# A change to a kernel

A Trainium2 kernel in raw Bass. Each change is traced through the code before it is run; then its result is given, and at the end why.

## The inputs

The reference program's inputs, by name, type and shape:

~~~text
x: float32 [8, 256, 128]
cond_64: float32 [8, 64]
mask_BxS_bf1: bool [8, 256]
L0_cond_g_norm: float32 [128]
L0_cond_Wq: float32 [128, 1024]
L0_cond_Wkv: float32 [128, 128]
L0_cond_q_scale: float32 [64]
L0_cond_k_scale: float32 [64]
L0_cond_null_attn_bias: float32 [16]
L0_cond_w0: float32 [1, 128]
L0_cond_b0: float32 [128]
L0_cond_g0: float32 [128]
L0_cond_w1: float32 [128, 128]
L0_cond_b1: float32 [128]
L0_cond_g1: float32 [128]
L0_cond_w2: float32 [128, 16]
L0_cond_b2: float32 [16]
L0_cond_Wout: float32 [1024, 128]
L0_cond_g_out: float32 [128]
L0_ffn_clip_x: float32 [1]
L0_ffn_clip_down: float32 [1]
L0_ffn_w_gate: float32 [352, 128]
L0_ffn_w_up: float32 [352, 128]
L0_ffn_w_down: float32 [128, 352]
~~~

## The kernel

This version passes the check below. Parts that the changes do not touch are left out, as marked.

~~~python
from contextlib import ExitStack
import concourse.bass as bass
from concourse import mybir
F32 = mybir.dt.float32
F32R = mybir.dt.float32r
BF16 = mybir.dt.bfloat16
I8 = mybir.dt.int8
I32 = mybir.dt.int32
U8 = mybir.dt.uint8
U16 = mybir.dt.uint16
ALU = mybir.AluOpType
ACT = mybir.ActivationFunctionType
AX = mybir.AxisListType
P = 128
B, N, C = 8, 256, 128
H, D = 16, 64
HP = H // 2
I = 352
IT = -(-I // P)
IL = I - (IT - 1) * P
SCALE = 8.0
EPS = 1e-5
QMAX = 127.0
ALL_KEYS = 0x0101
NEG = -1.0e38
KEYS1 = N + 2
KEYS0 = P + 2
KEYS = KEYS1 + KEYS0
BW = N + 1
TABW = N + P - 1
L_EXP, L_RECIP, L_NORM, L_TRANS, L_EVAC, L_VAL, L_OUT = 1, 2, 2, 5, 6, 8, 9
Q_FIRST = 4
Q_SQUARE, Q_POWER, Q_NORMALISE, Q_TRANS, Q_SPLIT = 1, 2, 3, 4, 5
NULLS = [(par, at, w) for par in range(2) for at, w in ((0, 1), (KEYS1 - 1, 2), (KEYS - 1, 1))]
FLUSH = 16
class Step:
    def __init__(self, b, parity, h, kind="loop"):
        self.b, self.parity, self.h, self.kind = b, parity, h, kind
        self.live = kind != "flush"
        self.next = (b + 1, 1 - parity) if kind in ("loop", "first") else None
        self.prev = (b - 1, 1 - parity) if kind != "first" else None
    def head(self, lag):
        h = self.h - lag
        if h >= 0:
            return (self.b * H + h, self.parity, h) if self.live else None
        return ((self.b - 1) * H + h + H, 1 - self.parity, h + H) if self.kind != "first" else None
    def quarter(self, lag):
        h = self.h - lag - Q_FIRST
        if h % 4 or not (self.next if h >= 0 else self.kind in ("loop", "last")):
            return None
        n, parity = self.next if h >= 0 else (self.b, self.parity)
        q = h % H // 4
        return 4 * n + q, q, parity
    def pair(self, lag):
        h = self.h - lag
        return self.b * HP + h // 2 if h >= 0 else (self.b - 1) * HP + (h + H) // 2
def held(eng, sem, value, passed):
    eng.wait_ge(sem, value)
    eng.sem_inc(passed, 1)
def over_batches(eng, step):
    for h in range(H):
        step(Step(0, 0, h, "first"))
    with eng.Fori(0, (B - 2) // 2) as i:
        for h in range(H):
            step(Step(2 * i + 1, 1, h))
        for h in range(H):
            step(Step(2 * i + 2, 0, h))
    for h in range(H):
        step(Step(B - 1, 1, h, "last"))
    for h in range(FLUSH):
        step(Step(B, 0, h, "flush"))
def build(nc, x, cond, mask, g_norm, Wq, Wkv, q_scale, k_scale, null_bias, w0, b0, g0, w1, b1, g1, w2, b2,
          Wout, g_out, clip_x, clip_down, w_gate, w_up, w_down, out):
    table_dram = nc.dram_tensor("relative_table", [H, TABW], F32, kind="Internal")
    with ExitStack() as ctx:
        def sb(name, shape, dt=F32):
            return ctx.enter_context(nc.sbuf_tensor(name, shape, dt))
        def sem(name):
            return ctx.enter_context(nc.semaphore(name))
# ... lines 80 to 88 left out
        X = sb("X", [P, 2 * B, C])
# ... lines 90 to 92 left out
        wkv = sb("wkv", [P, 2 * D])
        wout = sb("wout", [P, HP, C])
        gout = sb("gout", [P, 1])
        condk = sb("condk", [P, D])
# ... lines 97 to 99 left out
        vcol = sb("vcol", [P, 1])
        vnull = sb("vnull", [P, HP, H])
        unull = sb("unull", [H, C])
        nb = sb("nb", [P, H])
# ... lines 104 to 146 left out
        qn = sb("qn", [P, 8, D])
        qTh = [sb(f"qTh{i}", [P, HP, N], F32R) for i in range(2)]
        qTl = [sb(f"qTl{i}", [P, HP, N], F32R) for i in range(2)]
        score = sb("score", [P, 4, KEYS])
        negmax = sb("negmax", [P, 2, H, 2])
        rowsum = sb("rowsum", [P, 2, H, 2])
        rrow = sb("rrow", [P, 2, H, 2])
        pT = sb("pT", [P, 4, 3 * P])
        oT = sb("oT", [P, 2, HP, N])
        pnT = sb("pnT", [H, N])
        ost = sb("ost", [P, 2, 6])
# ... lines 158 to 183 left out
        bank = [ctx.enter_context(nc.psum_tensor(f"bank{i}", [P, 512], F32)) for i in range(8)]
        score_ps, trans_ps = bank[0:2], bank[2:4]
        val_ps, q_ps, qT_ps, misc = bank[4], bank[5], bank[6], bank[7]
        def y_out(s, t):
            return q_ps[:, 0:P] if t and s.kind == "flush" else misc[:, t * P:t * P + P]
        def null_out(s):
            return qT_ps[0:H, 0:N] if s.kind == "flush" else misc[0:H, N:2 * N]
        gate_ps, up_ps, down_ps = bank[0:3], bank[3:6], bank[6:8]
        q_ps0 = [bank[i] for i in (5, 2, 3, 4)]
# ... lines 193 to 201 left out
        null_v, null_p, null_t, null_a = sem("null_v"), sem("null_p"), sem("null_t"), sem("null_a")
        w_v, w_p, w_t, w_a, ffn_w = sem("w_v"), sem("w_p"), sem("w_t"), sem("w_a"), sem("ffn_w")
        x_stat, x_aggr, x_eps, x_rstd, x_norm = (sem(n) for n in ("x_stat", "x_aggr", "x_eps", "x_rstd", "x_norm"))
        xT_done, xT_ready, xT_low, kv_done, kv_ready = (sem(n) for n in (
# ... lines 206 to 213 left out
        s_done, scored, exped, inverted, normed = (sem(n) for n in (
            "s_done", "scored", "exped", "inverted", "normed"))
        pT_done, pT_ready, o_done, oT_ready = (sem(n) for n in ("pT_done", "pT_ready", "o_done", "oT_ready"))
        n_done, n_ready, y_done, y_stat, y_aggr, y_eps, y_rstd, y_norm, yT_done, yT_ready, y_max = (sem(n) for n in (
            "n_done", "n_ready", "y_done", "y_stat", "y_aggr", "y_eps", "y_rstd", "y_norm", "yT_done", "yT_ready",
            "y_max"))
        f_v, f_p, f_a, xq_ready, gu_done, gate_ready, h_ready, hmax_ready, hq_ready, down_done, res_ready = (
            sem(n) for n in ("f_v", "f_p", "f_a", "xq_ready", "gu_done", "gate_ready", "h_ready", "hmax_ready",
                             "hq_ready", "down_done", "res_ready"))
# ... lines 223 to 227 left out
        def row(v):
            return v.partition_broadcast(P)
        def col(v):
            return v.rearrange("(p a) -> p a", a=1)
# ... lines 232 to 264 left out
        def _(pool):
# ... lines 266 to 276 left out
            def power(src, dst, n, width, before, clamped, done, eps):
                before()
                if eps:
                    pool.tensor_scalar(src, src, EPS, 1.0, ALU.add, ALU.mult).then_inc(clamped, 1)
                else:
                    pool.tensor_scalar(src, src, 1e-24, None, ALU.max).then_inc(clamped, 1)
                pool.wait_ge(clamped, n + 1)
                pool.tensor_tensor(dst, src, neghalf[:, 0:width], ALU.pow).then_inc(done, 1)
            def x_power(n):
                power(mv[:, :, 1], rstd[:, :], n, 2, lambda: held(pool, x_aggr, 2 * (n + 1), pool_passed), x_eps, x_rstd, True)
            def k_power(n):
                power(kn2[:, :], rk[:, :], n, 2, lambda: held(pool, k_n2, 2 * (n + 1), pool_passed), k_clamp, k_rk, False)
            def q_power(c, q):
                power(qn2[:, q, :], rq[:, q, :], c, 8, lambda: held(pool, q_n2, c + 1, pool_passed), q_clamp, q_rq, False)
            def y_power(m):
                power(omv[:, :, 1], ors[:, :], m, 2, lambda: held(pool, y_aggr, 2 * (m + 1), pool_passed), y_eps, y_rstd, True)
            def mlp_power(layer):
                pool.wait_ge(mlp_v, 3 + 4 * layer)
                power(mmv[:, :, 1], mrs[:, :], 2 * layer, 2, lambda: None, mlp_p, mlp_p, True)
# ... lines 296 to 307 left out
            def step(s):
                if s.next and s.h == 5:
                    k_power(s.next[0])
                if quarter := s.quarter(Q_POWER):
                    c, q, _ = quarter
                    q_power(c, q)
                if head := s.head(L_NORM):
                    g, par, h = head
                    held(pool, inverted, g + 1, pool_passed)
                    for t, cols in ((1, slice(0, N + 1)), (0, slice(KEYS1, KEYS1 + P + 1))):
                        pool.tensor_scalar(prob[:, par, h, cols], prob[:, par, h, cols], rrow[:, par, h, t:t + 1],
                                           1.0, ALU.mult, ALU.mult).then_inc(normed, 1)
                if s.kind == "last" and s.h == 10:
                    pool.wait_ge(n_done, s.b)
                    pool.memset(wrow[:, 0:2, IT - 1, :], 0.0).then_inc(w_pad, 1)
                    pool.memset(wrow[:, 2, IT - 1, IL:P], 0.0).then_inc(w_pad, 1)
                if s.next and s.h == 0:
                    x_power(s.next[0])
                if s.prev and s.h == 12:
                    y_power(s.prev[0])
            over_batches(pool, step)
            def over_partitions(k):
                pool.wait_ge(f_v, 1 + 4 * k)
                pool.partition_all_reduce(gmax[:, k:k + 1], amax[:, k:k + 1], P,
                                          bass.bass_isa.ReduceOp.absmax).then_inc(f_p, 1)
            over_partitions(0)
            for k in range(4):
                pool.wait_ge(last_ready, 2 * (k + 1))
                pool.tensor_tensor(hT[:, IT - 1, 512 * k:512 * k + 512], last_gate[:, k % 2, :], last_up[:, k % 2, :],
                                   ALU.mult).then_inc(last_done, 1)
            over_partitions(1)
            for k in range(3):
                pool.wait_ge(scaled, k + 1)
                pool.tensor_tensor(res[:, 4 * k:4 * k + 4, :], res[:, 4 * k:4 * k + 4, :], X[:, 4 * k:4 * k + 4, :],
                                   ALU.add).then_inc(res_ready, 1)
        @block.scalar
        def _(act):
            for dst, src in ((w0b[:, :], row(w0[0])), (b0b[:, :], row(b0)), (g0b[:, :], row(g0))):
                act.dma_start(dst, src).then_inc(ld_mlp0, 16)
            act.dma_start(w1s[:, :], w1).then_inc(ld_w1, 16)
            def xT_evac(n, par):
                act.wait_ge(xT_done, n + 1)
                act.copy(xTh[par][:, :], misc[:, 0:N]).then_inc(xT_ready, 1)
                act.copy(xTr[:, :], misc[:, 0:N][:, ::-1]).then_inc(xT_ready, 1)
            def kv_evac(n):
                act.wait_ge(kv_done, n + 1)
                act.copy(kv[:, :, :], misc[:, N:2 * N].rearrange("p (t c) -> p t c", t=2)).then_inc(kv_ready, 1)
            def v_copy(n, par):
                if not isinstance(n, int) or n > 1:
                    act.wait_ge(o_done, HP * (n - 1))
                act.wait_ge(kv_ready, n + 1)
                act.copy(val[par][:, :, :], kv[:, :, D:2 * D]).then_inc(v_ready, 1)
            def kT_evac_hi(n, par):
                act.wait_ge(kT_done, n + 1)
                keysT = misc[:, :].rearrange("p (a k) -> p a k", a=2)
                act.copy(kTh[par][:, :, 1:N + 1], keysT).then_inc(kT_hi, 1)
                act.copy(kTh[par][:, :, KEYS1 + 1:KEYS1 + P + 1], keysT[:, :, P:N]).then_inc(kT_hi, 1)
            def q_square(c, ps):
                act.wait_ge(q_done, c + 1)
                act.wait_ge(q_n2, c) if not isinstance(c, int) or c > 0 else None
                act.activation(sq[:, :, :], ps[:, :].rearrange("p (h d) -> p h d", d=D), ACT.Square).then_inc(q_sq, 1)
            def qT_evac_hi(c, q, par):
                act.wait_ge(qT_done, c + 1)
                act.copy(qTh[par][:, 4 * (q // 2):4 * (q // 2) + 4, P * (q % 2):P * (q % 2) + P],
                         qT_ps[:, :].rearrange("p (k i) -> p k i", k=4)).then_inc(qT_hi, 1)
            def mlp_silu(layer, meanwhile):
                act.wait_ge(mlp_v, 5 + 4 * layer)
                act.activation(hid[:, :, :], hidn[:, :, :], ACT.Silu).then_inc(mlp_a, 1)
                meanwhile()
                act.wait_ge(mlp_t, 2 * layer + 1)
                act.copy(hidT[:, :], bank[0][:, 0:N]).then_inc(mlp_a, 1)
            act.wait_ge(consts, 2)
            act.activation(table_load[:, 0:1], neghalf[:, 0:1], ACT.Silu)
            mlp_silu(0, lambda: None)
            act.wait_ge(proj_ready, 2)
            act.copy(wqh[:, :], wq[:, :]).then_inc(wq_high, 1)
            xT_evac(0, 0)
            kv_evac(0)
            mlp_silu(1, lambda: q_square(0, q_ps0[0]))
            act.activation(table_load[:, 1:2], neghalf[:, 0:1], ACT.Exp)
            act.wait_ge(null_t, 1)
            for par, at, w in NULLS:
                act.copy(kTh[par][:, :, at:at + w],
                         misc[:, 0:2 * P].rearrange("p (a k) -> p a k", a=2)[:, :, 0:w]).then_inc(null_a, 1)
            q_square(1, q_ps0[1])
            kT_evac_hi(0, 0)
            v_copy(0, 0)
            for q in range(2):
                qT_evac_hi(q, q, 0)
                q_square(q + 2, q_ps0[q + 2])
            def ffn_weights(h):
                if h in (3, 4, 5):
                    k = h - 3
                    act.wait_ge(w_t, k + 1)
                    act.copy(wT[:, k, :, :], score_ps[k % 2][:, 0:IT * P].rearrange("p (t c) -> p t c", t=IT))\
                       .then_inc(w_a, 1)
                if h == 6:
                    act.wait_ge(w_t, 4)
                    act.copy(sdrow[:, :], score_ps[1][:, 0:C]).then_inc(w_a, 1)
            def step(s):
                if head := s.head(L_EVAC):
                    g, par, h = head
                    act.wait_ge(pT_done, g + 1)
                    pair = s.pair(L_EVAC)
                    if not isinstance(pair, int) or pair > 1:
                        act.wait_ge(o_done, pair - 1)
                    act.copy(pT[:, h % 4, :], trans_ps[h % 2][:, 0:3 * P]).then_inc(pT_ready, 1)
                if s.next:
                    n, par = s.next
                    if s.h == 3:
                        xT_evac(n, par)
                    if s.h == 4:
                        kv_evac(n)
                    if s.h == 8:
                        kT_evac_hi(n, par)
                    if s.h == 10:
                        v_copy(n, par)
                if quarter := s.quarter(Q_SQUARE):
                    q_square(quarter[0], q_ps)
                if quarter := s.quarter(Q_SPLIT):
                    qT_evac_hi(*quarter)
                if s.kind == "first":
                    if s.h in (2, 4):
                        q = 1 + s.h // 2
                        qT_evac_hi(q, q, 0)
                    if s.h == 14:
                        act.wait_ge(unull_done, 1)
                        act.copy(unull[:, :], misc[0:H, 0:C]).then_inc(unull_ready, 1)
                    if s.h == 15:
                        act.wait_ge(ld_misc, 16 * 5)
                        act.activation(sig[:, :], clips[:, :], ACT.Exp, scale=-1.0).then_inc(sig_exp, 1)
                if s.kind == "flush":
                    ffn_weights(s.h)
                if s.prev and s.h == 10:
                    m, _ = s.prev
                    act.wait_ge(n_done, m + 1)
                    act.copy(pnT[:, :], null_out(s)).then_inc(n_ready, 1)
                if head := s.head(L_EXP):
                    g, par, h = head
                    for t, cols in ((1, slice(0, N + 1)), (0, slice(KEYS1, KEYS1 + P + 1))):
                        act.wait_ge(scored, 2 * g + (1 if t else 2))
                        act.activation(prob[:, par, h, cols], score[:, h % 4, cols], ACT.Exp, scale=-1.0,
                                       bias=negmax[:, par, h, t:t + 1],
                                       accum_out=rowsum[:, par, h, t:t + 1]).then_inc(exped, 1)
            over_batches(act, step)
            act.activation(table_load[:, 2:3], neghalf[:, 0:1], ACT.Silu)
            for k in range(4):
                for f in range(IT):
                    n = k * (IT - 1) + f
                    act.wait_ge(gu_done, k * IT + f + 1)
                    if k + f == 0:
                        act.wait_ge(f_v, 4)
                    if f < IT - 1:
                        if n > 1:
                            act.wait_ge(h_ready, n - 1)
                        act.activation(gate[:, n % 2, :], gate_ps[f][:, :], ACT.Silu,
                                       scale=sgu[:, 0, f:f + 1]).then_inc(gate_ready, 1)
                    else:
                        if k > 1:
                            act.wait_ge(last_done, k - 1)
                        if k < 2:
# ... lines 469 to 480 left out
        def _(pe):
            def xT_make(n):
                pe.wait_ge(x_norm, 2 * (n + 1))
                for t in range(2):
                    last = pe.transpose(misc[:, t * P:t * P + P], xn[:, t, :], ident[:, :])
                last.then_inc(xT_done, 1)
            def kv_make(n):
                pe.wait_ge(xT_ready, 2 * (n + 1))
                for t in range(2):
                    last = pe.matmul(misc[:, N + t * P:N + t * P + P], xTr[:, t * P:t * P + P], wkv[:, :],
                                     start=True, stop=True)
                last.then_inc(kv_done, 1)
            def kT_make(n):
                pe.wait_ge(kz_ready, n + 1)
                for a in range(2):
                    for t in range(2):
                        last = pe.transpose(misc[:, a * N + t * P:a * N + t * P + P], kz[:, t, a * P:a * P + P],
                                            ident[:, :])
                last.then_inc(kT_done, 1)
            def q_make(c, q, par, ps):
                if not isinstance(c, int) or c >= 4:
                    pe.wait_ge(q_norm, c)
                for xx, ww in ((xTh, wqh), (xTh, wql), (xTl, wqh)):
                    last = pe.matmul(ps[:, :], xx[par][:, P * (q % 2):P * (q % 2) + P],
                                     ww[:, 512 * (q // 2):512 * (q // 2) + 512], start=xx is xTh and ww is wqh,
                                     stop=xx is xTl)
                last.then_inc(q_done, 1)
            def qT_make(c):
                pe.wait_ge(q_norm, c + 1)
                if not isinstance(c, int) or c > 0:
                    pe.wait_ge(qT_lo, c)
                for k in range(4):
                    last = pe.transpose(qT_ps[:, k * P:k * P + P], qn[:, 2 * k:2 * k + 2, :].rearrange("p a d -> p (a d)"),
                                        ident[:, :])
                last.then_inc(qT_done, 1)
            def mlp_turn(layer):
                pe.wait_ge(mlp_a, 2 * layer + 1)
                for t in range(2):
                    last = pe.transpose(bank[0][:, t * P:t * P + P], hid[:, t, :], ident[:, :])
                last.then_inc(mlp_t, 1)
                pe.wait_ge(mlp_a, 2 * layer + 2)
            pe.wait_ge(consts, 3)
            pe.wait_ge(ld_w1, 16)
            mlp_turn(0)
            for t in range(2):
                last = pe.matmul(bank[1][:, t * P:t * P + P], hidT[:, t * P:t * P + P], w1s[:, :], start=True, stop=True)
            last.then_inc(mlp_t, 1)
            xT_make(0)
            pe.wait_ge(proj_ready, 1)
            kv_make(0)
            pe.wait_ge(wq_low, 1)
            pe.wait_ge(xT_low, 1)
            q_make(0, 0, 0, q_ps0[0])
            pe.wait_ge(kv_ready, 1)
            pe.wait_ge(null_v, 2)
            for a in range(2):
                last = pe.transpose(misc[:, a * P:a * P + P], kz[:, 0, a * P:a * P + P], ident[:, :])
            last.then_inc(null_t, 1)
            mlp_turn(1)
            pe.wait_ge(ld_mlp, 16 * 4)
            pe.matmul(bank[1][0:H, 0:N], w2s[:, :], hidT[:, :], start=True, stop=True).then_inc(mlp_t, 1)
            q_make(1, 1, 0, q_ps0[1])
            pe.wait_ge(null_v, 2 + len(NULLS))
            kT_make(0)
            q_make(2, 2, 0, q_ps0[2])
            qT_make(0)
            q_make(3, 3, 0, q_ps0[3])
            pe.wait_ge(mask_ready, 1)
            least = pe.value_load(mask_min[:, :])
            qT_make(1)
            pe.wait_ge(mlp_v, 11)
            def ffn_weights(h):
                if h in (2, 3, 4):
                    k = h - 2
                    pe.wait_ge(w_v, 5 + k)
                    pe.wait_ge(scored, 2 * B * H)
                    if k > 1:
                        pe.wait_ge(w_a, k - 1)
                    for t in range(IT):
                        last = pe.matmul(score_ps[k % 2][:, t * P:t * P + P], wintb[:, k, t, :], identb[:, :],
                                         start=True, stop=True)
                    last.then_inc(w_t, 1)
                if h == 5:
                    pe.wait_ge(w_a, 2)
                    pe.wait_ge(w_v, 8)
                    pe.matmul(score_ps[1][:, 0:C], wrow[:, 2, 0, :], ident[:, :], start=True, stop=True).then_inc(w_t, 1)
            def null_output():
                pe.wait_ge(kT_lo, 4)
                pe.wait_ge(vnull_ready, 2)
                pe.wait_ge(ld_wout, 16)
                for k in range(HP):
                    last = pe.matmul(misc[0:H, 0:C], vnull[:, k, :], wout[:, k, :], start=k == 0, stop=k == HP - 1)
                last.then_inc(unull_done, 1)
            def step(s, masked):
                if s.live:
                    g = s.b * H + s.h
                    ps = score_ps[s.h % 2]
                    k, a = s.h // 2, s.h % 2
                    if s.h == 0:
                        pe.wait_ge(kT_lo, 2 * (s.b + 1))
                        pe.wait_ge(qT_lo, 4 * s.b + 2)
                    if s.h == HP:
                        pe.wait_ge(qT_lo, 4 * s.b + 4)
                    if not isinstance(g, int) or g > 1:
                        pe.wait_ge(scored, 2 * g - 2)
                    if masked:
                        pe.matmul(ps[:, 0:KEYS], ones_row[:, :], mrow[:, s.b, :], start=True, stop=True)
                    for t, c0, c1 in ((1, 0, KEYS1), (0, KEYS1, KEYS)):
                        for qq, kk in ((qTh, kTh), (qTh, kTl), (qTl, kTh)):
                            last = pe.matmul(ps[:, c0:c1], qq[s.parity][:, k, t * P:t * P + P],
                                             kk[s.parity][:, a, c0:c1], start=not masked and qq is qTh and kk is kTh,
                                             stop=qq is qTl,
                                             skip_group_check=True)
                    last.then_inc(s_done, 1)
                if s.next and s.h == 3:
                    n, _ = s.next
                    if not isinstance(n, int):
                        pe.wait_ge(yT_ready, n - 1)
                    xT_make(n)
                if s.prev and s.h == 15:
                    pe.wait_ge(y_norm, 2 * (s.prev[0] + 1))
                    for t in range(2):
                        last = pe.transpose(misc[:, t * P:t * P + P], yn[:, t, :], ident[:, :])
                    last.then_inc(yT_done, 1)
                if head := s.head(L_TRANS):
                    g, par, h = head
                    pe.wait_ge(normed, 2 * g + 2)
                    if not isinstance(g, int) or g > 1:
                        pe.wait_ge(pT_ready, g - 1)
                    for k, c0 in enumerate((KEYS1 + 1, P + 1, 1)):
                        last = pe.transpose(trans_ps[h % 2][:, k * P:k * P + P], prob[:, par, h, c0:c0 + P], ident[:, :])
                    last.then_inc(pT_done, 1)
                if s.h % 2 and (head := s.head(L_VAL)):
                    g, par, h = head
                    pe.wait_ge(pT_ready, g + 1)
                    if h == 1:
                        pe.wait_ge(v_ready, (s.b if s.h >= L_VAL else s.b - 1) + 1)
                    pair = s.pair(L_VAL)
                    if not isinstance(pair, int) or pair > 0:
                        pe.wait_ge(oT_ready, pair)
                    for blk, c0, c1, i0 in ((1, 0, N, 0), (0, N, N + P, P)):
                        for a in range(2):
                            last = pe.matmul(val_ps[a * D:a * D + D, i0:N], val[par][:, blk, :],
                                             pT[:, (h - 1 + a) % 4, c0:c1], start=blk == 1, stop=blk == 0,
                                             skip_group_check=True)
                    last.then_inc(o_done, 1)
                if s.kind == "first":
                    if s.h in (1, 3):
                        qT_make(2 + s.h // 2)
                    if s.h == 12:
                        null_output()
                    if s.h == 15:
                        pe.wait_ge(unull_ready, 1)
                if s.kind == "flush":
                    ffn_weights(s.h)
                if s.next:
                    n, par = s.next
                    if s.h == 3:
                        kv_make(n)
                    if s.h == 7:
                        kT_make(n)
                if quarter := s.quarter(0):
                    if quarter[1] == 0:
                        pe.wait_ge(xT_low, s.next[0] + 1)
                    q_make(*quarter, q_ps)
                if quarter := s.quarter(Q_TRANS):
                    qT_make(quarter[0])
                if s.prev:
                    m, par = s.prev
                    def y_products(t, pairs):
                        for k in pairs:
                            pe.matmul(y_out(s, t), oT[:, par, k, t * P:t * P + P], wout[:, k, :],
                                      start=k == 0, stop=False, skip_group_check=True)
                    def y_null(t):
                        pe.matmul(y_out(s, t), pnT[:, t * P:t * P + P], unull[:, :], start=False, stop=True,
                                  skip_group_check=True).then_inc(y_done, 1)
                    if s.h == 9:
                        if s.next:
                            pe.wait_ge(kT_lo, 2 * (s.b + 2))
                        elif s.live:
                            pe.wait_ge(yT_ready, m + 1)
                        for t, at in ((0, KEYS1), (1, 0)):
                            last = pe.transpose(null_out(s)[:, t * P:t * P + P], prob[:, par, :, at], ident[:, :])
                        last.then_inc(n_done, 1)
                    if s.live and s.h in (10, 11):
                        t = s.h - 10
                        if t == 0:
                            pe.wait_ge(n_ready, m + 1)
                            pe.wait_ge(oT_ready, HP * (m + 1))
                        y_products(t, range(HP))
                        y_null(t)
                    if not s.live and s.h in (1, 3, 5, 7, 9):
                        if s.h == 1:
                            pe.wait_ge(yT_ready, m + 1)
                        k = (s.h + 5) // 2
                        pe.wait_ge(oT_ready, HP * m + k + 1)
                        for t in range(2):
                            y_products(t, range(k + 1) if s.h == 1 else (k,))
                    if not s.live and s.h == 10:
                        pe.wait_ge(n_ready, m + 1)
                        y_null(0)
                        y_null(1)
            with pe.If(least != ALL_KEYS):
                pe.wait_ge(mask_ready, 4)
                over_batches(pe, lambda s: step(s, True))
            with pe.Else():
                over_batches(pe, lambda s: step(s, False))
            for k in range(4):
                pe.wait_ge(xq_ready, k + 1)
                for f in range(IT):
                    n = k * IT + f
                    if k and f == IT - 1:
                        pe.wait_ge(last_ready, 2 * k)
                    elif k:
                        pe.wait_ge(h_ready, (k - 1) * (IT - 1) + f + 1)
                    pe.matmul(gate_ps[f][:, :], wT[:, 0, f, :], xqb[:, 512 * k:512 * k + 512], start=True, stop=True)
                    pe.matmul(up_ps[f][:, :], wT[:, 1, f, :], xqb[:, 512 * k:512 * k + 512],
                              start=True, stop=True).then_inc(gu_done, 1)
            for k in range(4):
                pe.wait_ge(hq_ready, IT * (k + 1))
                if k > 1:
                    pe.wait_ge(scaled, k - 1)
                for j in range(4):
                    i0 = (4 * k + j) * P
                    for f in range(IT):
                        last = pe.matmul(down_ps[k % 2][:, j * P:j * P + P], hqb[:, f, i0:i0 + P], wT[:, 2, f, :],
                                         start=f == 0, stop=f == IT - 1)
                last.then_inc(down_done, 1)
        @block.vector
        def _(dve):
            def x_stats(n):
                for t in range(2):
                    dve.bn_stats(stat[:, t, :], X[:, 2 * n + t, :]).then_inc(x_stat, 1)
                held(dve, x_stat, 2 * (n + 1), dve_passed)
                for t in range(2):
                    dve.bn_aggr(mv[:, t, :], stat[:, t, :]).then_inc(x_aggr, 1)
            def x_normalise(n):
                dve.wait_ge(x_rstd, n + 1)
                dve.wait_ge(x_aggr, 2 * (n + 1))
                for t in range(2):
                    dve.tensor_scalar(xn[:, t, :], X[:, 2 * n + t, :], mv[:, t, 0:1], rstd[:, t:t + 1],
                                      ALU.subtract, ALU.mult).then_inc(x_norm, 1)
            def xT_split_low(n, par):
                dve.wait_ge(xT_ready, 2 * (n + 1))
                dve.tensor_tensor(xTl[par][:, :], xTr[:, ::-1], xTh[par][:, :].bitcast(F32),
                                  ALU.subtract).then_inc(xT_low, 1)
            def k_norm2(n):
                dve.wait_ge(kv_ready, n + 1)
                for t in range(2):
                    dve.tensor_tensor_reduce(ksq[:, t, :], kv[:, t, 0:D], kv[:, t, 0:D], 1.0, 0.0,
                                             ALU.mult, ALU.add, kn2[:, t:t + 1]).then_inc(k_n2, 1)
            def k_scale_out(src, t):
                dst = kz[:, t, :].rearrange("p (a r) -> p a r", r=D)[:, 0::3, :]
                return dve.scalar_tensor_tensor(dst, src.unsqueeze(1).broadcast_to([P, 2, D]), rk[:, t:t + 1],
                                                qks[:, :].unsqueeze(1).broadcast_to([P, 2, D]), ALU.mult, ALU.mult)
            def k_normalise(n):
                dve.wait_ge(k_rk, n + 1)
                for t in range(2):
                    last = k_scale_out(kv[:, t, 0:D], t)
                last.then_inc(kz_ready, 1)
            def kT_evac_lo(n, par):
                dve.wait_ge(kT_hi, 2 * (n + 1))
                keysT = misc[:, :].rearrange("p (a k) -> p a k", a=2)
                for c0, k0, w in ((1, 0, N), (KEYS1 + 1, P, P)):
                    dve.tensor_tensor(kTl[par][:, :, c0:c0 + w], keysT[:, :, k0:k0 + w],
                                      kTh[par][:, :, c0:c0 + w].bitcast(F32), ALU.subtract).then_inc(kT_lo, 1)
            def q_norm2(c, q):
                dve.wait_ge(q_sq, c + 1)
                dve.tensor_reduce(qn2[:, q, :], sq[:, :, :], AX.X, ALU.add).then_inc(q_n2, 1)
            def q_normalise(c, q, ps):
                dve.wait_ge(q_rq, c + 1)
                if not isinstance(c, int) or c > 0:
                    dve.wait_ge(qT_done, c)
                dve.tensor_tensor(qn[:, :, :], ps[:, :].rearrange("p (h d) -> p h d", d=D),
                                  rq[:, q, :].unsqueeze(2).broadcast_to([P, 8, D]), ALU.mult).then_inc(q_norm, 1)
            def qT_evac_lo(c, q, par):
                dve.wait_ge(qT_hi, c + 1)
                dst = (slice(None), slice(4 * (q // 2), 4 * (q // 2) + 4), slice(P * (q % 2), P * (q % 2) + P))
                dve.tensor_tensor(qTl[par][dst], qT_ps[:, :].rearrange("p (k i) -> p k i", k=4),
                                  qTh[par][dst].bitcast(F32), ALU.subtract).then_inc(qT_lo, 1)
# ... lines 761 to 786 left out
            def mask_least():
                dve.wait_ge(ld_rows, 16 * 2)
                dve.tensor_reduce(mask_min[:, :], mask_u[:, :].bitcast(U16), AX.X, ALU.min).then_inc(mask_ready, 1)
# ... lines 790 to 802 left out
            def q_operands():
                dve.wait_ge(wq_high, 1)
                dve.tensor_tensor(wql[:, :], wq[:, :], wqh[:, :].bitcast(F32), ALU.subtract).then_inc(wq_low, 1)
                xT_split_low(0, 0)
# ... lines 807 to 836 left out
            dve.tensor_scalar(mrow[0:1, :, 1:N + 1], mask_v[:, :, ::-1], 1.0, -NEG, ALU.subtract,
                              ALU.mult).then_inc(mask_ready, 1)
            def ffn_weights(h):
                if h == 0:
                    dve.wait_ge(ld_ffn, 16 * 5)
                    dve.tensor_reduce(wmax[:, 0:2, :], wrow[:, 0:2, :, :], AX.X, ALU.max,
                                      apply_absolute_value=True).then_inc(w_v, 1)
                if h == 1:
                    dve.tensor_reduce(wmax[:, 2, 0:1], wrow[:, 2, :, :].rearrange("p t c -> p (t c)"), AX.X, ALU.max,
                                      apply_absolute_value=True).then_inc(w_v, 1)
                    dve.wait_ge(w_v, 4)
                    dve.tensor_copy(wmax[:, 2, 1:IT], wmax[:, 2, 0:1].broadcast_to([P, IT - 1])).then_inc(ffn_w, 1)
                    dve.wait_ge(ffn_w, 1)
                    dve.tensor_scalar(wsc[:, :, :], wmax[:, :, :], 1.0 / QMAX, 1e-30, ALU.mult,
                                      ALU.max).then_inc(ffn_w, 1)
                    dve.wait_ge(ffn_w, 2)
                    dve.reciprocal(winv[:, :, :], wsc[:, :, :]).then_inc(ffn_w, 1)
                if h in (2, 3, 4):
                    k = h - 2
                    dve.wait_ge(ffn_w, 3)
                    dve.tensor_tensor(wint[:, k, :, :], wrow[:, k, :, :],
                                      winv[:, k, :].unsqueeze(2).broadcast_to([P, IT, P]), ALU.mult).then_inc(ffn_w, 1)
                    dve.wait_ge(ffn_w, 4 + k)
                    dve.tensor_copy(wintb[:, k, :, :], wint[:, k, :, :]).then_inc(w_v, 1)
                if h == 4:
                    dve.tensor_copy(wrow[:, 2, 0, :], wsc[:, 2, 0:1].broadcast_to([P, P])).then_inc(w_v, 1)
            def null_values():
                dve.wait_ge(ld_misc, 16 * 5)
                dve.wait_ge(consts, 8)
                for a in range(2):
                    dst = vnull[a * D:a * D + D, :, :].rearrange("p k h -> p (k h)")[:, a::H + 2]
                    dve.tensor_copy(dst, vcol[a * D:a * D + D, 0:1].broadcast_to([D, HP])).then_inc(vnull_ready, 1)
            dve.wait_ge(w_p, 1)
            def step(s):
                if s.h % 2 == 0 and (head := s.head(L_OUT)):
                    g, par, h = head
                    pair = s.pair(L_OUT)
                    dve.wait_ge(o_done, pair + 1)
                    dve.tensor_copy(oT[:, par, h // 2, :], val_ps[:, 0:N]).then_inc(oT_ready, 1)
                if s.live:
                    g = s.b * H + s.h
                    if s.kind == "first" and s.h % 4 == 0:
                        dve.wait_ge(ld_bias[s.h // 4], 16)
                    held(dve, s_done, g + 1, dve_passed)
                    ps, par, slot = score_ps[s.h % 2], s.parity, s.h % 4
                    for t, c0, w in ((1, 0, N + 1), (0, KEYS1, P + 1)):
                        dve.tensor_tensor_reduce(score[:, slot, c0:c0 + w], ps[:, c0:c0 + w], bias[:, s.h, 0:w],
                                                 -1.0, -3.0 * NEG, ALU.add, ALU.min,
                                                 negmax[:, par, s.h, t:t + 1]).then_inc(scored, 1)
                if head := s.head(L_RECIP):
                    g, par, h = head
                    dve.wait_ge(exped, 2 * g + 2)
                    dve.reciprocal(rrow[:, par, h, :], rowsum[:, par, h, :]).then_inc(inverted, 1)
                if s.next:
                    n, _ = s.next
                    if s.h == 0:
                        if s.kind == "first":
                            dve.wait_ge(ld_x, 16)
                        x_stats(n)
                    if s.h == 1:
                        x_normalise(n)
                    if s.h == 3:
                        xT_split_low(n, 1 - s.parity)
                    if s.h == 6:
                        k_normalise(n)
                if s.prev:
                    m, _ = s.prev
                    if s.h == 12:
                        dve.wait_ge(y_done, 2 * (m + 1))
                        for t in range(2):
                            dve.bn_stats(ost[:, t, :], y_out(s, t)).then_inc(y_stat, 1)
                        held(dve, y_stat, 2 * (m + 1), dve_passed)
                        for t in range(2):
                            dve.bn_aggr(omv[:, t, :], ost[:, t, :]).then_inc(y_aggr, 1)
                    if s.h == 13:
                        dve.wait_ge(y_rstd, m + 1)
                        for t in range(2):
                            dve.tensor_scalar(yn[:, t, :], y_out(s, t), omv[:, t, 0:1], ors[:, t:t + 1],
                                              ALU.subtract, ALU.mult).then_inc(y_norm, 1)
                if s.next:
                    n, par = s.next
                    if s.h == 4:
                        k_norm2(n)
                    if s.h == 8:
                        kT_evac_lo(n, par)
                if quarter := s.quarter(Q_SQUARE):
                    c, q, _ = quarter
                    q_norm2(c, q)
                if quarter := s.quarter(Q_NORMALISE):
                    c, q, _ = quarter
                    q_normalise(c, q, q_ps)
                if quarter := s.quarter(Q_SPLIT):
                    qT_evac_lo(*quarter)
                if s.kind == "first":
                    if s.h in (0, 1):
                        q_normalise(2 + s.h, 2 + s.h, q_ps0[2 + s.h])
                    if s.h in (2, 5):
                        q = 2 + s.h // 5
                        qT_evac_lo(q, q, 0)
                    if s.h == 8:
                        null_values()
                if (s.kind == "last" and s.h >= 14) or (s.kind == "flush" and s.h < 3):
                    ffn_weights(s.h - 14 if s.live else s.h + 2)
                if s.prev:
                    m, _ = s.prev
                    if s.h == 15:
                        dve.wait_ge(yT_done, m + 1)
                        dve.tensor_scalar(yT[:, bass.ds(m * N, N)], misc[:, 0:N], gout[:, 0:1], None, ALU.mult)\
                           .then_inc(yT_ready, 1)
                        dve.wait_ge(yT_ready, m + 2)
                        dve.tensor_reduce(ymax[:, bass.ds(m, 1)], yT[:, bass.ds(m * N, N)], AX.X, ALU.max,
                                          apply_absolute_value=True).then_inc(y_max, 1)
            over_batches(dve, step)
            def scales(k):
                dve.wait_ge(f_p, k + 1)
                dve.scalar_tensor_tensor(asc[:, k:k + 1], sig[:, k:k + 1], 1.0 / QMAX, gmax[:, k:k + 1], ALU.mult,
                                         ALU.mult).then_inc(f_v, 1)
                dve.wait_ge(f_v, 2 + 4 * k)
                dve.reciprocal(ainv[:, k:k + 1], asc[:, k:k + 1]).then_inc(f_v, 1)
                dve.wait_ge(f_v, 3 + 4 * k)
            def h_absmax(k, f):
                if f == IT - 1:
                    dve.wait_ge(last_done, k + 1)
                else:
                    dve.wait_ge(h_ready, k * (IT - 1) + f + 1)
                dve.tensor_reduce(hmax[:, k * IT + f:k * IT + f + 1], hT[:, f, 512 * k:512 * k + 512], AX.X, ALU.max,
                                  apply_absolute_value=True).then_inc(hmax_ready, 1)
            dve.wait_ge(sig_exp, 1)
            dve.tensor_scalar(sig[:, :], sig[:, :], 1.0, None, ALU.add).then_inc(ffn_w, 1)
            dve.wait_ge(ffn_w, 7)
            dve.reciprocal(sig[:, :], sig[:, :]).then_inc(ffn_w, 1)
            dve.wait_ge(y_max, B)
            dve.tensor_reduce(amax[:, 0:1], ymax[:, :], AX.X, ALU.max).then_inc(f_v, 1)
            scales(0)
            dve.tensor_scalar(sgu[:, :, :], wsc[:, 0:2, :], asc[:, 0:1], None, ALU.mult).then_inc(f_v, 1)
            for k in range(4):
                cols = slice(512 * k, 512 * k + 512)
                dve.tensor_scalar(xq[:, cols], yT[:, cols], ainv[:, 0:1], None, ALU.mult).then_inc(x8, 1)
                if k < 2:
                    dve.wait_ge(x8, k + 1)
                    dve.tensor_copy(xqb[:, cols], xq[:, cols]).then_inc(xq_ready, 1)
            for k in range(4):
                for f in range(IT - 1):
                    n = k * (IT - 1) + f
                    dve.wait_ge(gate_ready, n + 1)
                    dve.scalar_tensor_tensor(hT[:, f, 512 * k:512 * k + 512], up_ps[f][:, :], sgu[:, 1, f:f + 1],
                                             gate[:, n % 2, :], ALU.mult, ALU.mult).then_inc(h_ready, 1)
                    if f:
                        h_absmax(k, f - 1)
                h_absmax(k, IT - 2)
                if k:
                    h_absmax(k - 1, IT - 1)
            h_absmax(3, IT - 1)
            dve.wait_ge(hmax_ready, 4 * IT)
            dve.tensor_reduce(amax[:, 1:2], hmax[:, :], AX.X, ALU.max).then_inc(f_v, 1)
            scales(1)
            def h_quantise(k):
                for f in range(IT):
                    cols = slice(512 * k, 512 * k + 512)
                    dve.tensor_scalar(hq[:, f, cols], hT[:, f, cols], ainv[:, 1:2], None, ALU.mult).then_inc(h8, 1)
            def down_scale(k):
                dve.wait_ge(down_done, k + 1)
                dve.tensor_tensor(res[:, 4 * k:4 * k + 4, :], down_ps[k % 2][:, :].rearrange("p (j c) -> p j c", j=4),
                                  sds[:, :].unsqueeze(1).broadcast_to([P, 4, C]), ALU.mult).then_inc(scaled, 1)
            h_quantise(0)
            dve.tensor_scalar(sds[:, :], sdrow[:, :], asc[:, 1:2], None, ALU.mult).then_inc(f_v, 1)
            h_quantise(1)
# ... lines 1004 to 1011 left out
_INS = ['x', 'cond_64', 'mask_BxS_bf1', 'L0_cond_g_norm', 'L0_cond_Wq', 'L0_cond_Wkv', 'L0_cond_q_scale',
# ... lines 1013 to 1015 left out
_OUTS = [((B, N, C), 'float32')]
def kernel(**inputs):
# ... lines 1018 to 1023 left out
    for name in _INS:
        a = _np.ascontiguousarray(inputs[name])
        arrays[f"in_{name}_dram"] = a
        args.append(nc.dram_tensor(f"in_{name}_dram", a.shape, _mybir.dt.from_np(a.dtype), kind="ExternalInput").ap())
    for i, (shape, dtype) in enumerate(_OUTS):
        dt = _mybir.dt.from_np(_np.dtype(dtype))
        args.append(nc.dram_tensor(f"out_{i}_dram", shape, dt, kind="ExternalOutput").ap())
# ... lines 1031 to 1035 left out
~~~

## The check

Each version is built for the chip and then run in the instruction-level simulator with its race detector on. The run must end, and the outputs must be finite and agree with the reference within bounds. A version can fail by a data race, a semaphore race, a deadlock, NaN or inf, wrong values, a read of memory that it has not written, or a refusal by the build. The simulator fills memory that was never written with NaN and refuses most reads of bytes that still belong to an earlier tile.

## Change 1, to the kernel above

~~~diff
--- before.py
+++ after.py
@@ -396,12 +396,12 @@
                 qT_evac_hi(q, q, 0)
                 q_square(q + 2, q_ps0[q + 2])
             def ffn_weights(h):
-                if h in (3, 4, 5):
-                    k = h - 3
+                if h in (11, 12, 13):
+                    k = h - 11
                     act.wait_ge(w_t, k + 1)
                     act.copy(wT[:, k, :, :], score_ps[k % 2][:, 0:IT * P].rearrange("p (t c) -> p t c", t=IT))\
                        .then_inc(w_a, 1)
-                if h == 6:
+                if h == 14:
                     act.wait_ge(w_t, 4)
                     act.copy(sdrow[:, :], score_ps[1][:, 0:C]).then_inc(w_a, 1)
             def step(s):
@@ -550,8 +550,8 @@
             qT_make(1)
             pe.wait_ge(mlp_v, 11)
             def ffn_weights(h):
-                if h in (2, 3, 4):
-                    k = h - 2
+                if h in (10, 11, 12):
+                    k = h - 10
                     pe.wait_ge(w_v, 5 + k)
                     pe.wait_ge(scored, 2 * B * H)
                     if k > 1:
@@ -560,7 +560,7 @@
                         last = pe.matmul(score_ps[k % 2][:, t * P:t * P + P], wintb[:, k, t, :], identb[:, :],
                                          start=True, stop=True)
                     last.then_inc(w_t, 1)
-                if h == 5:
+                if h == 13:
                     pe.wait_ge(w_a, 2)
                     pe.wait_ge(w_v, 8)
                     pe.matmul(score_ps[1][:, 0:C], wrow[:, 2, 0, :], ident[:, :], start=True, stop=True).then_inc(w_t, 1)
@@ -669,13 +669,13 @@
                             pe.wait_ge(oT_ready, HP * (m + 1))
                         y_products(t, range(HP))
                         y_null(t)
-                    if not s.live and s.h in (1, 3, 5, 7, 9):
+                    if not s.live and s.h in (1, 2, 3, 5, 7, 9):
                         if s.h == 1:
                             pe.wait_ge(yT_ready, m + 1)
-                        k = (s.h + 5) // 2
-                        pe.wait_ge(oT_ready, HP * m + k + 1)
+                        pairs = {1: (0, 1), 2: (2, 3)}.get(s.h, ((s.h + 5) // 2,))
+                        pe.wait_ge(oT_ready, HP * m + pairs[-1] + 1)
                         for t in range(2):
-                            y_products(t, range(k + 1) if s.h == 1 else (k,))
+                            y_products(t, pairs)
                     if not s.live and s.h == 10:
                         pe.wait_ge(n_ready, m + 1)
                         y_null(0)
@@ -935,8 +935,8 @@
                         qT_evac_lo(q, q, 0)
                     if s.h == 8:
                         null_values()
-                if (s.kind == "last" and s.h >= 14) or (s.kind == "flush" and s.h < 3):
-                    ffn_weights(s.h - 14 if s.live else s.h + 2)
+                if (s.kind == "last" and s.h == 14) or (s.kind == "flush" and s.h in (1, 3, 5, 7)):
+                    ffn_weights(0 if s.live else (s.h + 1) // 2)
                 if s.prev:
                     m, _ = s.prev
                     if s.h == 15:
~~~

### Trace

1. The diff, hunk by hunk.
 - ACT `ffn_weights`: copies k=0..2 move from flush h=3,4,5 to h=11,12,13, and the `sdrow` copy moves from h=6 to h=14. Touches banks 0 and 1, wT, sdrow, `w_t`, `w_a`.
 - PE `ffn_weights`, first part: matmuls k=0..2 move from h=2,3,4 to h=10,11,12. Banks 0, 1, 0; waits `w_v`, `scored`, `w_a`.
 - PE, second part: the wrow matmul into bank 1 moves from h=5 to h=13.
 - PE `y_products`: pairs 0..3 at h=1 become (0,1) at h=1 and (2,3) at h=2. Touches oT, misc, q_ps, `oT_ready`.
 - DVE: piece 0 stays at last h=14; pieces 1,2,3,4 go from last h=15 and flush 0,1,2 to flush h=1,3,5,7. Touches wmax, wsc, winv, wint, wintb, wrow, `w_v`, `ffn_w`.

2. DVE mapping. `(s.h + 1) // 2` for 1,3,5,7 gives 1,2,3,4, so every piece runs exactly once. Piece 1 waits `w_v` 4. Pieces 0 and 1 add one each, so the count before them is 2, set in unprinted code that is unchanged. Pieces 2 and 3 bring it to 5 and 6, and piece 4 to 7 and then 8. `ffn_w` runs 1,2,3 in piece 1, then 4,5,6; the later `wait_ge(ffn_w, 7)` follows the sig add. The counts agree.

3. Can the new positions deadlock? PE h=10 needs `w_v` 5 from DVE flush 3; h=11 needs 6 from flush 5; h=12 needs 7 from flush 7 and `w_a` 1 from ACT h=11; h=13 needs `w_a` 2 from ACT h=12 and `w_v` 8. The DVE at flush 2, 4, 6 waits `o_done` for pairs 4, 5, 6, which PE posts at h=1, 3, 5; pair 7 (flush 8) comes from PE h=7. ACT h=10 waits `n_done` from PE h=9, and PE waits `n_ready` only after issuing its h=10 weights. DVE h=12 waits `y_done`, posted at PE h=10, and its piece 4 is already behind it. No cycle appears.

4. y split, by hand with m=7, HP=8. At h=1: `pairs` (0,1), wait 56+2=58. At h=2: (2,3), wait 60. The default of `.get` gives 4,5,6,7 at h=3,5,7,9, with waits 61..64. Each pair enters once, and `start=k == 0` occurs only at h=1. Pair 3 is copied at DVE flush 0 and pair 4 at flush 2, both reachable.

5. Could another start clear the open y sums between h=1 and h=10? The sums sit in misc (bank 7) and q_ps (bank 5). During flush `null_out` goes to qT_ps (bank 6), transposes go to banks 2 and 3, values to bank 4, and the weights to banks 0 and 1. No start touches banks 5 or 7. The `yT_ready` 8 wait at h=1 still comes before any of these writes.

6. Weight banks inside the flush. k=0 writes bank 0, k=1 bank 1; `scored` 2*B*H retires the DVE's score reads. k=2 rewrites bank 0 after `w_a` 1, and the row matmul rewrites bank 1 after `w_a` 2. ACT reads each bank only after `w_t` k+1, or 4. Within the flush both directions are closed.

7. After the flush, who releases banks 0 and 1 to the gate matmuls? `gate_ps = bank[0:3]`, so for k=0 the first writes are into bank 0 (f=0) and bank 1 (f=1). The printed PE lines before them are `pe.wait_ge(xq_ready, k + 1)` alone, since `if k and f == IT - 1` and `elif k` are both skipped at k=0. The last ACT reads are the wT[:,2] copy of bank 0 (third `w_a`, ACT h=13) and the sdrow copy of bank 1 (fourth `w_a`, ACT h=14). PE's highest `w_a` wait is 2.

8. Does `xq_ready` carry an ordering after those ACT copies? Going back: `xq_ready` 1 is a DVE increment following `scales(0)`, which waits `f_p` from Pool, which waits `f_v` from DVE. Before that come `y_max`, `yT_done` from PE h=15, `y_norm` from DVE h=13, `y_rstd` from Pool, `y_aggr` from DVE, and `y_done` from PE h=10. The last link to ACT is `pe.wait_ge(n_ready, m + 1)` in h=10, set by the pnT copy at ACT h=10. `sig_exp` is from the first batch. Before the change the weight copies at ACT h=3..6 preceded that pnT copy on the strict FIFO ACT queue, so `n_ready` covered them. Now h=13 and h=14 follow it, and the link covers neither.

9. Other links from ACT to PE between h=13 and the gate loop: PE h=13 waits `w_a` 2, which covers the copies at ACT h=11 and 12, so wT[:,0] and wT[:,1] are ready when the gate and up matmuls read them. PE h=14 has no ACT wait; h=15 waits only `y_norm`. Nothing reaches the third or fourth `w_a`. The unprinted lines before the loops cannot add one, and the code between PE's over_batches and the gate matmul is printed in full.

10. So the PE write to bank 0 for k=0, f=0 is unordered with ACT's read of bank 0 for wT[:,2], and the write to bank 1 with ACT's read for sdrow. The Trainium skill's PSUM page says that a TensorE write and a ScalarE read in one bank and quadrant at once are not arbitrated but raise a collision. In time the ACT copies probably finish long before, since the y norm, the transposes and the partition reduction lie between; a plain run might well give right numbers. A detector that asks for an ordering would still find none.

11. Later readers. wT[:,2] is read by the down matmuls after `hq_ready`, downstream of `gate_ready` from ACT after the copies. sdrow is read by the DVE's sds after all gates. Those are ordered.

12. Weighing: the counts, y sums and progress hold. What remains is the missing release of banks 0 and 1 between ACT's last two weight copies and the first gate matmuls, absent on every schedule. The forecast is a data race on PSUM, first at bank 0 or bank 1.

Verdict before the run: it fails with a data race (chance of passing: 6 in 100).

### Result

The version failed with a data race.

~~~text
PsumBankConflict: PSUM bank conflict (core 0): PE WRITE(bank0) and the earlier Activation READ(bank0) both use PSUM bank 0, partitions 0-31, and nothing orders them: the earlier instruction is Activation instruction #526 and engine PE is only synchronized with Activation instructions through #525.
Prior Instruction I-1610 : ACT TensorCopy wait:S[w_t]>=3 out=[dt.bfloat16@wT_set+768:[[1152, 128], [1, 384]]] in=[dt.float32@bank0_set:[[512, 128], [1, 384]]]  update:S[w_a]++1
Current Instruction I-5127 :  PE Matmult wait:S[xq_ready]>=1 out=[dt.float32@bank0_set:[[512, 128], [1, 512]]] in=[dt.bfloat16@oT_set+1024:[[8192, 128], [1, 512]], dt.bfloat16@wT_set:[[1152, 128], [1, 128]]] start_tensor_calc=True stop_tensor_calc=True tile_size=(128, 128) tile_position=(0, 0) 
  F
~~~

## Trying a fix

Steps 7 to 10 found this: Activation #526, the `S[w_t]>=3` copy, reads bank0, and the PE Matmult behind `xq_ready` overwrites it, ordered only through #525. Waiting for `w_a` 4 before the gate loop also covers the bank 1 `sdrow` copy.

~~~diff
--- before.py
+++ after.py
@@ -686,4 +686,5 @@
             with pe.Else():
                 over_batches(pe, lambda s: step(s, False))
+            pe.wait_ge(w_a, 4)
             for k in range(4):
                 pe.wait_ge(xq_ready, k + 1)
~~~

ACT makes three `wT` increments of `w_a` and one for `sdrow`, so 4 is reached and covers both bank reads on either mask branch. Their inputs are issued by PE h=12 and h=13, before the new wait, so no cycle forms. Banks 2 to 5 were released before `n_ready` or `yT_done`. The remaining risk is a fault in unprinted aliasing that this race hid; a pass is likely. Chance of passing: 92 in 100.

The patched version passed the check.

The run confirms that the race is gone in the simulator; the patched version was not run on a chip. The wait for `w_a` 4 cures the fault and keeps every moved piece. It asks slightly more than the fault needs: at k=0 the f=0 gate matmul needs only the third increment, and f=1 the fourth. By the code, waits for 3 and 4 there, inside the loop, would do; no run tried them. No run tested bank 1 alone.

## Why change 1 failed

Reuse of a PSUM bank by another engine in the same quadrant needs an order from the earlier access to the later one, here from ACT's read to PE's write, even where other work makes an overlap improbable. The Trainium skill's PSUM page gives the ground: two engines in one bank and quadrant at once are not arbitrated, and the hardware raises an error. Before the change, ACT's in-order queue put these reads ahead of the pnT copy, so `pe.wait_ge(n_ready, m + 1)` covered them.

The trace in hindsight. Steps 7 to 9 decided it: the highest `w_a` count that PE awaited was 2.

Step 8 is false where it calls `n_ready` in h=10 the last link to ACT: PE's wait for `w_a` 2 at h=13 also comes before `yT_done`, so the chain covers the copies at ACT h=11 and 12 as well, as step 9 says of that wait. Its conclusion about the two copies at ACT h=13 and 14 stands.

Step 2's starting `w_v` count of 2 rests on left-out lines. Step 10's "probably finish long before" is an estimate; no run measured it.

The failing run settles the doubt between the banks in favour of bank 0. The code shows a second conflict of the same kind at bank 1, which that run did not report. The patched version orders both reads, since its wait covers all four `w_a` increments.

To carry over. When work on a shared PSUM bank is moved later on one engine, check whether the bank's next user on another engine was ordered only through a later event on that engine's in-order queue, and whether the moved access now falls behind that event.
